# Ordering of the carrier writes on the Pool engine in the expert-row gather

A Trainium2 kernel in raw Bass, reviewed for correctness before it was run.

## The reference

~~~python
import numpy as np
import jax
import jax.numpy as jnp
def _softmax(x, axis=-1):
    return jax.nn.softmax(x, axis=axis)
def _gelu(x):
    return jax.nn.gelu(x, approximate=True)
def _silu(x):
    return jax.nn.silu(x)
def _sigmoid(x):
    return jax.nn.sigmoid(x)
def _layernorm(x, axis=-1, eps=1e-05):
    m = jnp.mean(x, axis=axis, keepdims=True)
    v = jnp.var(x, axis=axis, keepdims=True)
    return (x - m) / jnp.sqrt(v + eps)
def _scatter_add(tgt, idx, src, axis=0):
    return tgt.at[idx].add(src)
def _segment_sum(src, seg, n):
    return jax.ops.segment_sum(src, seg, n)
kernel_name = 'mk_decoder_postln_d1_seqx_r4_dc0676'
def setup_inputs(seed: int=0):
    np.random.seed(seed)
    _w = jnp.asarray
    def _rec_inputs():
        import jax
        import jax.numpy as jnp
        _rk = jax.random.key(seed)
        x = -0.000125 + 0.9999 * jax.random.normal(jax.random.fold_in(_rk, 1), (4, 512, 512), jnp.float32)
        _lenS = 512 - jax.random.randint(jax.random.fold_in(_rk, 7), (4,), 0, max(1, 512 // 4) + 1, jnp.int32)
        _lenS2 = 512 - jax.random.randint(jax.random.fold_in(_rk, 8), (4,), 0, max(1, 512 // 4) + 1, jnp.int32)
        _ctx_2048P = jax.random.normal(jax.random.fold_in(_rk, 11), (4, 16, 512), jnp.float32)
        _ctx_2048c = jax.random.dirichlet(jax.random.fold_in(_rk, 511), 0.3 * jnp.ones((16,), jnp.float32), (4, 512))
        _ctx_2048t = jnp.einsum('bsk,bkd->bsd', _ctx_2048c, _ctx_2048P)
        _ctx_2048t = _ctx_2048t * jax.lax.rsqrt(jnp.mean(jnp.square(_ctx_2048t)) + 1e-12) * 0.953939
        ctx_2048 = -0.00010331 + 0.999899 * (_ctx_2048t + 0.3 * jax.random.normal(jax.random.fold_in(_rk, 611), (4, 512, 512), jnp.float32))
        _validS = jnp.arange(512)[None, :] < _lenS[:, None]
        _validS2 = jnp.arange(512)[None, :] < _lenS2[:, None]
        _causal = jnp.tril(jnp.ones((512, 512), dtype=bool))
        mask_Bx1xS2_ff0 = jnp.where(jnp.ones((4, 1, 512), dtype=bool), 0.0, -1000000000.0).astype(jnp.float32)
        return (x, ctx_2048, mask_Bx1xS2_ff0)
    x, ctx_2048, mask_Bx1xS2_ff0 = _rec_inputs()
    def _L0_attn_setup():
        import jax, jax.numpy as jnp
        import numpy as np
        B, S, D = (4, 1024, 512)
        IDENTITY_WEIGHT = 0.5
        ROT_DIM = D // 2
        def _layernorm(x, gamma, beta, eps=1e-05):
            mu = jnp.mean(x, axis=-1, keepdims=True)
            var = jnp.var(x, axis=-1, keepdims=True)
            return (x - mu) * jax.lax.rsqrt(var + eps) * gamma + beta
        def _rotary(t, rot_dim, theta=10000.0):
            seq = t.shape[-2]
            inv_freq = 1.0 / theta ** (jnp.arange(0, rot_dim, 2, dtype=jnp.float32) / rot_dim)
            freqs = jnp.arange(seq, dtype=jnp.float32)[:, None] * inv_freq[None, :]
            freqs = jnp.repeat(freqs, 2, axis=-1)
            cos, sin = (jnp.cos(freqs), jnp.sin(freqs))
            t_rot, t_pass = (t[..., :rot_dim], t[..., rot_dim:])
            x1, x2 = (t_rot[..., 0::2], t_rot[..., 1::2])
            rot_half = jnp.stack([-x2, x1], axis=-1).reshape(t_rot.shape)
            return jnp.concatenate([t_rot * cos + rot_half * sin, t_pass], axis=-1)
        def _cos_sim(x):
            return x / jnp.linalg.norm(x, axis=-1, keepdims=True)
        key = jax.random.key(seed)
        ks = jax.random.split(key, 3)
        scale = 0.02
        return {'X': jax.random.normal(ks[0], (B, S, D), jnp.float32), 'W_in': jax.random.normal(ks[1], (D, 3 * D), jnp.float32) * scale, 'b_in': jnp.zeros((3 * D,), jnp.float32), 'W_out': jax.random.normal(ks[2], (D, D), jnp.float32) * scale, 'b_out': jnp.zeros((D,), jnp.float32), 'gamma': jnp.ones((D,), jnp.float32), 'beta': jnp.zeros((D,), jnp.float32)}
    _L0_attn_all = _L0_attn_setup()
    _L0_attn_in = {k: v for k, v in _L0_attn_all.items() if k in ('W_in', 'b_in', 'W_out', 'b_out', 'gamma', 'beta')}
    del _L0_attn_all
    def _L0_xattn_setup():
        import jax, jax.numpy as jnp
        import numpy as np
        FP8_E4M3_MAX = 448.0
        EPS = 1e-12
        def _fp8_quant_dequant(x):
            amax = jnp.max(jnp.abs(x))
            scale = FP8_E4M3_MAX / jnp.maximum(amax, EPS)
            q = jnp.clip(x * scale, -FP8_E4M3_MAX, FP8_E4M3_MAX).astype(jnp.float8_e4m3fn)
            return q.astype(jnp.float32) / scale
        key = jax.random.key(seed)
        k1, k2 = jax.random.split(key)
        B, M, K, N = (32, 128, 512, 512)
        inp = jax.random.normal(k1, (B, M, K), dtype=jnp.float32)
        weight = jax.random.normal(k2, (B, K, N), dtype=jnp.float32)
        bias = jnp.zeros((B, 1, N), dtype=jnp.float32)
        return {'input': inp, 'weight': weight, 'bias': bias}
    _L0_xattn_all = _L0_xattn_setup()
    _L0_xattn_in = {k: v for k, v in _L0_xattn_all.items() if k in ()}
    del _L0_xattn_all
    def _L0_ffn_setup():
        import jax, jax.numpy as jnp
        import numpy as np
        HIDDEN = 512
        INTER = 2048
        RETRIEVAL = 128
        NUM_EXPERTS = 1024
        NUM_KEYS = 64
        TOP_K = 8
        B, S = (4, 512)
        key = jax.random.key(seed)
        ks = jax.random.split(key, 8)
        sc = 0.02
        return {'hidden_states': jax.random.normal(ks[0], (B, S, HIDDEN), jnp.float32), 'W_q': jax.random.normal(ks[1], (HIDDEN, RETRIEVAL), jnp.float32) * sc, 'keys': jax.random.normal(ks[2], (2, RETRIEVAL // 2, NUM_KEYS), jnp.float32) * sc, 'down_embed': jax.random.normal(ks[3], (NUM_EXPERTS, HIDDEN), jnp.float32) * sc, 'up_embed': jax.random.normal(ks[4], (NUM_EXPERTS, HIDDEN), jnp.float32) * sc, 'gate_w': jax.random.normal(ks[5], (HIDDEN, INTER), jnp.float32) * sc, 'up_w': jax.random.normal(ks[6], (HIDDEN, INTER), jnp.float32) * sc, 'down_w': jax.random.normal(ks[7], (INTER, HIDDEN), jnp.float32) * sc}
    _L0_ffn_all = _L0_ffn_setup()
    _L0_ffn_in = {k: v for k, v in _L0_ffn_all.items() if k in ('W_q', 'keys', 'down_embed', 'up_embed', 'gate_w', 'up_w', 'down_w')}
    del _L0_ffn_all
    return {'x': x, 'ctx_2048': ctx_2048, 'mask_Bx1xS2_ff0': mask_Bx1xS2_ff0, 'L0_attn_W_in': _L0_attn_in['W_in'], 'L0_attn_b_in': _L0_attn_in['b_in'], 'L0_attn_W_out': _L0_attn_in['W_out'], 'L0_attn_b_out': _L0_attn_in['b_out'], 'L0_attn_gamma': _L0_attn_in['gamma'], 'L0_attn_beta': _L0_attn_in['beta'], 'L0_ffn_W_q': _L0_ffn_in['W_q'], 'L0_ffn_keys': _L0_ffn_in['keys'], 'L0_ffn_down_embed': _L0_ffn_in['down_embed'], 'L0_ffn_up_embed': _L0_ffn_in['up_embed'], 'L0_ffn_gate_w': _L0_ffn_in['gate_w'], 'L0_ffn_up_w': _L0_ffn_in['up_w'], 'L0_ffn_down_w': _L0_ffn_in['down_w']}
def reference(x, ctx_2048, mask_Bx1xS2_ff0, L0_attn_W_in, L0_attn_b_in, L0_attn_W_out, L0_attn_b_out, L0_attn_gamma, L0_attn_beta, L0_ffn_W_q, L0_ffn_keys, L0_ffn_down_embed, L0_ffn_up_embed, L0_ffn_gate_w, L0_ffn_up_w, L0_ffn_down_w):
    import jax
    import jax.numpy as jnp
    def _L0_attn_ref(X, W_in, b_in, W_out, b_out, gamma, beta):
        import jax, jax.numpy as jnp
        import numpy as np
        B, S, D = (4, 1024, 512)
        IDENTITY_WEIGHT = 0.5
        ROT_DIM = D // 2
        def _layernorm(x, gamma, beta, eps=1e-05):
            mu = jnp.mean(x, axis=-1, keepdims=True)
            var = jnp.var(x, axis=-1, keepdims=True)
            return (x - mu) * jax.lax.rsqrt(var + eps) * gamma + beta
        def _rotary(t, rot_dim, theta=10000.0):
            seq = t.shape[-2]
            inv_freq = 1.0 / theta ** (jnp.arange(0, rot_dim, 2, dtype=jnp.float32) / rot_dim)
            freqs = jnp.arange(seq, dtype=jnp.float32)[:, None] * inv_freq[None, :]
            freqs = jnp.repeat(freqs, 2, axis=-1)
            cos, sin = (jnp.cos(freqs), jnp.sin(freqs))
            t_rot, t_pass = (t[..., :rot_dim], t[..., rot_dim:])
            x1, x2 = (t_rot[..., 0::2], t_rot[..., 1::2])
            rot_half = jnp.stack([-x2, x1], axis=-1).reshape(t_rot.shape)
            return jnp.concatenate([t_rot * cos + rot_half * sin, t_pass], axis=-1)
        def _cos_sim(x):
            return x / jnp.linalg.norm(x, axis=-1, keepdims=True)
        Xn = _layernorm(X, gamma, beta)
        QKV = Xn @ W_in + b_in
        Q, K, V = jnp.split(QKV, 3, axis=-1)
        K = _rotary(K, ROT_DIM)
        V = _rotary(V, ROT_DIM)
        A = jnp.sum(_cos_sim(K) * _cos_sim(V), axis=-2)
        A = (1.0 - IDENTITY_WEIGHT) * A + IDENTITY_WEIGHT
        Y = A[:, None, :] * Q
        Y = Y @ W_out + b_out
        return Y + X
    def _L0_xattn_ref(input, weight, bias):
        import jax, jax.numpy as jnp
        import numpy as np
        FP8_E4M3_MAX = 448.0
        EPS = 1e-12
        def _fp8_quant_dequant(x):
            amax = jnp.max(jnp.abs(x))
            scale = FP8_E4M3_MAX / jnp.maximum(amax, EPS)
            q = jnp.clip(x * scale, -FP8_E4M3_MAX, FP8_E4M3_MAX).astype(jnp.float8_e4m3fn)
            return q.astype(jnp.float32) / scale
        x_dq = _fp8_quant_dequant(input)
        w_dq = _fp8_quant_dequant(weight)
        out = jnp.einsum('bmk,bkn->bmn', x_dq, w_dq)
        out = out + bias
        return out
    def _L0_ffn_ref(hidden_states, W_q, keys, down_embed, up_embed, gate_w, up_w, down_w):
        import jax, jax.numpy as jnp
        import numpy as np
        HIDDEN = 512
        INTER = 2048
        RETRIEVAL = 128
        NUM_EXPERTS = 1024
        NUM_KEYS = 64
        TOP_K = 8
        B, S = (4, 512)
        b, s, h = hidden_states.shape
        n = b * s
        queries = (hidden_states @ W_q).reshape(2, n, RETRIEVAL // 2)
        routing = jnp.einsum('tnd,tdk->tnk', queries, keys)
        scores2, idx2 = jax.lax.top_k(routing, TOP_K)
        sx, sy = (scores2[0], scores2[1])
        ix, iy = (idx2[0], idx2[1])
        all_scores = (sx[:, :, None] + sy[:, None, :]).reshape(n, TOP_K * TOP_K)
        all_idx = (ix[:, :, None] * NUM_KEYS + iy[:, None, :]).reshape(n, TOP_K * TOP_K)
        scores, pk = jax.lax.top_k(all_scores, TOP_K)
        indices = jnp.take_along_axis(all_idx, pk, axis=-1)
        de = down_embed[indices]
        ue = up_embed[indices]
        x = hidden_states.reshape(n, h)
        ew = jnp.einsum('nh,nkh->nk', x, de)
        ew = jax.nn.silu(ew) * jax.nn.softmax(scores, axis=-1)
        experts_states = jnp.einsum('nk,nkh->nh', ew, ue).reshape(b, s, h)
        mlp = jax.nn.silu(x @ gate_w) * (x @ up_w) @ down_w
        return mlp.reshape(b, s, h) + experts_states
    x = _layernorm(x + _L0_attn_ref(x, L0_attn_W_in, L0_attn_b_in, L0_attn_W_out, L0_attn_b_out, L0_attn_gamma, L0_attn_beta), axis=-1)
    x = _layernorm(x + _L0_xattn_ref(x, ctx_2048, mask_Bx1xS2_ff0), axis=-1)
    x = _layernorm(x + _L0_ffn_ref(x, L0_ffn_W_q, L0_ffn_keys, L0_ffn_down_embed, L0_ffn_up_embed, L0_ffn_gate_w, L0_ffn_up_w, L0_ffn_down_w), axis=-1)
    return x
_drawn_inputs = setup_inputs
def setup_inputs(seed=0):
    import zlib
    import numpy as np
    out = dict(_drawn_inputs(seed))
    spreads = {'L0_attn_b_in': (0.0, 0.1),
     'L0_attn_b_out': (0.0, 0.1),
     'L0_attn_gamma': (1.0, 0.553),
     'L0_attn_beta': (0.0, 0.392)}
    factors = {'L0_ffn_W_q': 8.0, 'L0_ffn_keys': 8.0, 'L0_ffn_down_embed': 8.0, 'L0_ffn_up_embed': 8.0}
    for name, (base, spread) in spreads.items():
        noise = np.random.default_rng([zlib.crc32(name.encode()), seed]).standard_normal(out[name].shape)
        drawn = base * np.exp(spread * noise) if base else spread * noise
        out[name] = jnp.asarray(drawn.astype(out[name].dtype))
    for name, factor in factors.items():
        out[name] = (out[name] * factor).astype(out[name].dtype)
    return out
~~~

## The kernel before

This version failed with a data race:

~~~text
RaceCondition: Single-core race (core 0)
WRITE(carrier2) without proper synchronization with prior op WRITE(carrier2) which is Pool instruction #136, but this WRITE is only synchronized with Pool instructions through #135.
Prior Instruction I-1944 :  PL TensorTensor wait:S[pick_done]>=R[Pool_tmp_1941] out=[dt.float32@carrier2_set:[[8, 1], [1, 1]]] in=[dt.float32@neg_half_set:[[8, 1], [1, 1]], dt.float32@neg_half_set:[[8, 1], [1, 1]]] op=AluOpType.mult 
Current Instruction I-2029 :  PL TensorTensor wait:S[pick_done]>=R[Pool_tmp_2026] out=[dt.float32@carrier2_set:[[8, 1], [1, 1]]] in=[dt.float32@neg_half_set:[[8, 1], [1, 1]], dt.float32@neg_half_set:[[8, 1], [1, 1]]] op=AluOpType.mult 
~~~

Parts that the change does not touch are left out, as marked.

~~~python
from contextlib import ExitStack
import numpy as np
import concourse.bass as bass
from concourse import mybir
F32 = mybir.dt.float32
F32R = mybir.dt.float32r
BF16 = mybir.dt.bfloat16
I32 = mybir.dt.int32
U32 = mybir.dt.uint32
ALU = mybir.AluOpType
ACT = mybir.ActivationFunctionType
AX = mybir.AxisListType
P = 128
B, S, D = 4, 512, 512
KC = D // P
NT = B * S // P
TB = S // P
ROT = D // 2
F = 2048
GF = 256
GC = GF // P
NG = F // GF
NE, NK, TOPK, DQ = 1024, 64, 8, 64
LN_EPS = 1e-5
# ... lines 25 to 27 left out
EXPONENT_BITS = 0x7F800000
RING = 8
BODY = 8
C_ID, C_MIX, C_IOTA, C_TRIG = 0, P, 4 * P, 4 * P + TOPK
C_ALL = C_TRIG + TB * 2 * P
# ... lines 33 to 59 left out
def decoder_layer(nc, x, ctx, mask, w_in, b_in, w_out, b_out, gamma, beta, w_q, keys, down_embed, up_embed,
                  gate_w, up_w, down_w, consts, out):
    x2_dram = nc.dram_tensor("x2_dram", (P, NT * D), F32, kind="Internal").ap()
    table_dram = nc.dram_tensor("table_dram", (NE, 2 * D), F32, kind="Internal").ap()
# ... lines 64 to 72 left out
    with ExitStack() as whole:
        def sem(name):
            return whole.enter_context(nc.semaphore(name))
        def keep(name, shape, dt):
            return whole.enter_context(nc.sbuf_tensor(name, shape, dt))
        gu = [whole.enter_context(nc.psum_tensor(f"gu{i}", [P, 512], F32)) for i in range(4)]
        ob = [whole.enter_context(nc.psum_tensor(f"ob{i}", [P, 512], F32)) for i in range(4)]
# ... lines 80 to 82 left out
        iota8 = keep("iota8", [P, TOPK], F32)
        neg_half = keep("neg_half", [P, 8], F32)
        ones_row = keep("ones_row", [1, P], F32)
        stat6 = keep("stat6", [P, TB, 6], F32)
# ... lines 87 to 105 left out
        with ExitStack() as first:
            def sb(name, shape, dt):
                return first.enter_context(nc.sbuf_tensor(name, shape, dt))
# ... lines 109 to 135 left out
            rsum = sb("rsum", [P, 8], F32)
            carrier = sb("carrier", [1, 1], F32)
            amul = sb("amul", [P, KC], F32)
            x_in = [sem(f"x_in{b}") for b in range(B)]
# ... lines 140 to 159 left out
            def _(sp):
# ... lines 161 to 202 left out
                sp.dma_start(table_dram[:, D:2 * D], up_embed).then_inc(table_in, 16)
            @block.gpsimd
            def _(pool):
                own = Steps(pool, s_psteps)
                nc.gpsimd.memset(neg_half[:], -0.5).then_inc(s_pool_const, 1)
                nc.gpsimd.memset(ones_row[:], 1.0).then_inc(s_pool_const, 1)
                pool.wait_ge(s_pool_const, 2)
                for b in range(B):
                    pool.wait_ge(var_ready, b + 1)
                    nc.gpsimd.tensor_tensor(rstd[:, b * TB:(b + 1) * TB], var_eps[:, b * TB:(b + 1) * TB], neg_half[:, 0:TB], ALU.pow).then_inc(rstd_ready, 1)
                def ctx_round(b):
                    pool.wait_ge(c_round, b + 1)
                    own.did(nc.gpsimd.tensor_tensor(stage[1][:], stage[1][:], stage[0][:], ALU.add))
                    own.wait()
                    nc.gpsimd.tensor_tensor(ctx_q[:, bass.ds(b * KC * D, KC * D)], stage[1][:], stage[0][:], ALU.subtract).then_inc(c_quant, 1)
                def batch(b, later):
                    for i in range(TB):
                        pool.wait_ge(xhat_done, TB * b + i + 1)
                        if not later and i == 0:
                            pool.wait_ge(bias_done, 1)
                        nc.gpsimd.tensor_tensor(tile(TB * b + i), tile(TB * b + i), half_bo[:], ALU.add).then_inc(xb_done, 1)
                    for i in range(TB):
                        pool.wait_ge(sq_done, 2 * (TB * b + i + 1))
                        if later or i >= 2:
                            pool.wait_ge(asum_mm, TB * b + i - 1)
                        own.did(nc.gpsimd.tensor_tensor(rnorm[:, i % 2], norm2[:, i % 2], neg_half[:, 0:2], ALU.pow))
                        own.wait()
                        nc.gpsimd.tensor_tensor(wgt[:, i % 2], rnorm[:, i % 2, 0:1], rnorm[:, i % 2, 1:2], ALU.mult).then_inc(wgt_ready, 1)
                    if later:
                        ctx_round(b - 1)
                    pool.wait_ge(var2_ready, b + 1)
                    if later:
                        pool.wait_ge(x1_done, TB * b)
                    nc.gpsimd.tensor_tensor(rstd2[:], var2[:], neg_half[:, 0:TB], ALU.pow).then_inc(rstd2_ready, 1)
                batch(0, False)
                loop_base = own.n
                own.base, own.n = 0, 0
                per = TB + 1
                with pool.Fori(1, B) as b:
                    own.base, own.n = loop_base + per * (b - 1), 0
                    batch(b, True)
# ... lines 244 to 291 left out
            def _(dve):
                own = Steps(dve, s_steps)
                def carry():
                    nc.vector.tensor_copy(carrier[:], neg_half[0:1, 0:1])
                def stats(src, dst6, dst2, n, looped):
                    if looped:
# ... lines 298 to 307 left out
                for c in range(KC):
                    nc.vector.tensor_copy(bet_all[:, c], bet[:, c:c + 1].broadcast_to([P, P])).then_inc(bet_ready, 1)
                own.did(nc.vector.tensor_scalar(half_bo[:], half_bo[:], 0.5, None, ALU.mult))
                def x_stats(b):
                    dve.wait_ge(x_in[b], 16)
                    stats(lambda i: tile(b * TB + i), stat6, lambda i: mv[:, b * TB + i], TB, False)
                    nc.vector.tensor_scalar(var_eps[:, b * TB:(b + 1) * TB], mv[:, b * TB:(b + 1) * TB, 1], LN_EPS, None, ALU.add).then_inc(var_ready, 1)
                def w_split(c):
                    dve.wait_ge(w_raw[c], 16)
                    dve.wait_ge(w_hi_done, c + 1)
                    nc.vector.scalar_tensor_tensor(w_lo[:, c, :], stage[c % 2][:, 0:3 * D], gam[:, c:c + 1], w_hi[:, c, :].bitcast(F32), ALU.mult, ALU.subtract).then_inc(w_lo_done, 1)
                x_stats(0)
                w_split(0)
# ... lines 321 to 337 left out
                def ctx_binade(b):
                    dve.wait_ge(c_y, b + 1)
                    own.did(nc.vector.tensor_scalar(stage[0][:].bitcast(U32), stage[1][:].bitcast(U32), EXPONENT_BITS, None, ALU.bitwise_and))
                    own.wait()
                    nc.vector.tensor_scalar(stage[0][:], stage[0][:], FP8_MIN_NORMAL, ROUND_TO_4_BITS, ALU.max, ALU.mult).then_inc(c_round, 1)
                def spread_scale(amax, n, dst, k):
                    own.did(nc.vector.tensor_reduce(amax1[:, 0:1], amax, AX.X, ALU.max))
# ... lines 345 to 352 left out
                    own.wait()
                    nc.vector.tensor_scalar(arow[0:1, 0:1], arow[0:1, 2:3], FP8_MAX, None, ALU.mult).then_inc(arow_done, 1)
                    dve.wait_ge(amax_b, 2 * k + 2)
                    nc.vector.tensor_copy(dst[:], ob[1][:, 0:2]).then_inc(scale_done, 1)
                def finish_x1(b):
                    dve.wait_ge(rstd2_ready, b + 1)
                    for i in range(TB):
                        own.did(nc.vector.tensor_scalar(tile(TB * b + i), tile(TB * b + i), mv2[:, i, 0:1], rstd2[:, i:i + 1], ALU.subtract, ALU.mult))
                        own.wait()
                        nc.vector.tensor_reduce(amax_x[:, bass.ds(TB * b + i, 1)], tile(TB * b + i), AX.X, ALU.max, apply_absolute_value=True).then_inc(x1_done, 1)
                def batch(b, later):
                    def normalise(i):
                        j = TB * b + i
                        if later or i >= 2:
                            dve.wait_ge(xt_mm, j - 1)
                        nc.vector.tensor_scalar(xhat[:, i % 2], tile(j), mv[:, bass.ds(j, 1), 0], rstd[:, bass.ds(j, 1)], ALU.subtract, ALU.mult).then_inc(xhat_done, 1)
                    def low(i):
                        dve.wait_ge(hi_done, TB * b + i + 1)
# ... lines 371 to 384 left out
                    for i in range(TB):
# ... lines 386 to 394 left out
                        dve.wait_ge(kv_out, j + 1)
                        own.did(nc.vector.tensor_tensor(both, k_t, v_t, ALU.mult))
                        own.did(nc.vector.tensor_tensor(cross[:].rearrange("p (n t) -> p n t", t=2), k_t[:, 0:ROT].rearrange("p (n t) -> p n t", t=2),
                                                        v_t[:, 0:ROT].rearrange("p (n t) -> p n t", t=2)[:, :, ::-1], ALU.mult))
                        own.wait()
                        cos2 = trig[:, i, 0].unsqueeze(2).broadcast_to([P, P, 2])
                        sin2 = trig[:, i, 1].unsqueeze(2).broadcast_to([P, P, 2])
                        own.did(nc.vector.tensor_tensor(cosp.rearrange("p (n t) -> p n t", t=2), both[:, 0:ROT].rearrange("p (n t) -> p n t", t=2), cos2, ALU.mult))
                        nc.vector.tensor_tensor(sinp.rearrange("p (n t) -> p n t", t=2), cross[:].rearrange("p (n t) -> p n t", t=2), sin2, ALU.mult).then_inc(prod_done, 1)
                        if i + 1 < TB:
                            dve.wait_ge(prod_done, j + 1)
# ... lines 406 to 411 left out
                    dve.wait_ge(mix_mm, b + 1)
                    nc.vector.tensor_scalar(amul[:], ob[1][:, 0:KC], 0.5, 0.5, ALU.mult, ALU.add).then_inc(amul_done, 1)
                    for c in range(KC):
                        dve.wait_ge(yhi_done, KC * b + c + 1)
                        if c == 0:
                            dve.wait_ge(amul_done, b + 1)
                        nc.vector.scalar_tensor_tensor(y_lo[:, c], qT[:, c], amul[:, c:c + 1], y_hi[:, c].bitcast(F32), ALU.mult, ALU.subtract).then_inc(ylo_done, 1)
                    for i in range(TB):
                        dve.wait_ge(att_mm, TB * b + i + 1)
                        dve.wait_ge(xb_done, TB * b + i + 1)
                        nc.vector.scalar_tensor_tensor(tile(TB * b + i), tile(TB * b + i), 2.0, ob[2 + i % 2][:], ALU.mult, ALU.add).then_inc(z_done, 1)
                    dve.wait_ge(z_done, TB * b + TB)
                    stats(lambda i: tile(TB * b + i), stat6, lambda i: mv2[:, i], TB, later)
# ... lines 425 to 439 left out
                dve.wait_ge(scale_done, 2)
                own.did(nc.vector.tensor_tensor(unscale[:], scale_x[:, 1:2], scale_c[:, 1:2], ALU.mult))
                own.wait()
                nc.vector.tensor_scalar(unscale[:], unscale[:], 1.0 / FP8_MAX, 1.0 / FP8_MAX, ALU.mult, ALU.mult).then_inc(scale_done, 1)
                first_steps.append(own.base + own.n)
            @block.tensor
# ... lines 446 to 505 left out
                    nc.tensor.matmul(ob[1][:, 2:4], ident[:], rsum[:, 2:4], start=False, stop=True, skip_group_check=True).then_inc(mix_mm, 1)
                    if not later:
                        pe.wait_ge(wo_lo_done, 1)
                    for i in range(TB):
                        if i == 0:
                            pe.wait_ge(ylo_done, KC * b + KC)
                        if i >= 2:
                            pe.wait_ge(z_done, TB * b + i - 1)
                        for k in range(KC):
                            last = three(ob[2 + i % 2][:], y_hi[:, k, i * P:(i + 1) * P], y_lo[:, k, i * P:(i + 1) * P], wo_hi[:, k], wo_lo[:, k], k == 0, k == KC - 1)
                        last.then_inc(att_mm, 1)
                    if not later:
                        spread(0)
                pe.wait_ge(bet_ready, KC)
                for k in range(KC):
                    pe.wait_ge(w_raw[k], 16)
                    for n in range(2):
                        nc.tensor.matmul(gu[n][:], bet_all[:, k], stage[k % 2][:, (1 + n) * D:(2 + n) * D], start=(k == 0), stop=(k == KC - 1))
                    for c in range(KC):
                        last = nc.tensor.matmul(ob[2][:, c:c + 1], stage[k % 2][:, c * P:(c + 1) * P], bet[:, k:k + 1], start=(k == 0 and c == 0), stop=(k == KC - 1 and c == KC - 1), skip_group_check=True)
                    last.then_inc(bias_mm, 1)
                pe.wait_ge(s_const, 64)
                pe.wait_ge(s_pool_const, 2)
                pe.wait_ge(bias_done, 1)
                pe.wait_ge(w_lo_done, KC)
                batch(0, False)
                with pe.Fori(1, B) as b:
                    batch(b, True)
                spread(1)
        with ExitStack() as second:
            def sb(name, shape, dt):
                return second.enter_context(nc.sbuf_tensor(name, shape, dt))
            x2_hi = sb("x2_hi", [P, KC, NT * P], F32R)
            x2_lo = sb("x2_lo", [P, KC, NT * P], F32R)
            gate_s = [[sb(f"gate_{h}{s}", [P, KC, GF], F32R) for h in ("hi", "lo")] for s in range(2)]
            up_s = [[sb(f"up_{h}{s}", [P, KC, GF], F32R) for h in ("hi", "lo")] for s in range(2)]
            down_s = [[sb(f"down_{h}{s}", [P, GC, D], F32R) for h in ("hi", "lo")] for s in range(2)]
            wq_s = [down_s[1][h][:, 0, :].rearrange("p (c n) -> p c n", c=KC) for h in range(2)]
            w_stage = [sb(f"w_stage{i}", [P, KC * GF], F32) for i in range(2)]
            mid = [sb(f"mid{c}", [P, 512], F32) for c in range(GC)]
            h_hi = sb("h_hi", [P, GC, 512], F32R)
            h_lo = sb("h_lo", [P, GC, 512], F32R)
            scratch = sb("scratch", [P, 4 * 2 * D], F32)
            x2_tok = [sb(f"x2_tok{i}", [P, D], F32) for i in range(2)]
            last_row = sb("last_row", [P, 2 * D], F32)
            carrier = sb("carrier2", [1, TOPK], F32)
            junk2 = sb("junk2", [P, D], BF16)
            key_sb = sb("key_sb", [P, 2, NK], F32)
            route8 = sb("route8", [P, TB, 2, TOPK], F32)
            route_i = sb("route_i", [P, TB, 2, TOPK], U32)
            best = sb("best", [P, NT, TOPK], F32)
            pick = sb("pick", [P, NT, TOPK], F32)
            prob = sb("prob", [P, NT, TOPK + 1], F32)
            pick_i = sb("pick_i", [P, NT, TOPK], I32)
            row_i = [sb(f"row_i{i}", [P, TOPK], I32) for i in range(2)]
            denom = sb("denom", [P, NT], F32)
            dots = sb("dots", [P, 2, TOPK + 1], F32)
            gates = sb("gates", [P, 2, TOPK + 1], F32)
            coef = sb("coef", [P, 2, TOPK + 1], F32)
            y_q = [scratch[:, i * D:(i + 1) * D] for i in range(2)]
            m_q = [scratch[:, (2 + i) * D:(3 + i) * D] for i in range(2)]
            x_q = scratch[:, 4 * D:6 * D].bitcast(BF16).rearrange("p (t c n) -> p t c n", t=TB, c=KC)
            mask_row = scratch[:, 6 * D:7 * D]
            ctx_f32 = ctx_q[:].bitcast(F32)
            qT = ctx_f32[:, 0:NT * P]
            routing = ctx_f32[:, NT * P:2 * NT * P].rearrange("p (t s k) -> p t s k", t=NT, s=2)
            pairs = scratch[:, 0:TB * NK].rearrange("p (t a b) -> p t a b", t=TB, a=TOPK)
            chosen = scratch[:, TB * NK:2 * TB * NK].rearrange("p (t a b) -> p t a b", t=TB, a=TOPK)
            at_u = scratch[:, 2 * TB * NK:2 * TB * NK + 3 * TB * TOPK].bitcast(U32).rearrange("p (w t a) -> p w t a", w=3, t=TB)
            at_f = scratch[:, 3 * TB * NK:3 * TB * NK + 2 * TB * TOPK].rearrange("p (w t a) -> p w t a", w=2, t=TB)
            sel_f = scratch[:, 4 * TB * NK:4 * TB * NK + 4 * TB * TOPK].rearrange("p (w t a) -> p w t a", w=4, t=TB)
            rows = [ctx_f32[:, k * 2 * D:(k + 1) * 2 * D] for k in range(4)] + [scratch[:, k * 2 * D:(k + 1) * 2 * D] for k in range(4)]
            mask_in, w_in_s, key_in, x2_out, row_in, x2_in = sem("mask_in"), [sem("w_in0"), sem("w_in1")], sem("key_in"), [sem(f"x2_out{b}") for b in range(B)], sem("row_in"), [sem("x2_in0"), sem("x2_in1")]
            x1t_mm, y_done, q_done, xm_done, cross_mm, z2_done, v3_ready, r3_ready, x2_done, x2t_mm, h2_done, l2_done = (
                sem(n) for n in ("x1t_mm", "y_done", "q_done", "xm_done", "cross_mm", "z2_done", "v3_ready", "r3_ready", "x2_done", "x2t_mm", "h2_done", "l2_done"))
            whi_done, wlo_done = sem("whi_done"), sem("wlo_done")
            gate_mm, up_mm, silu_done, mid_done, hhi_done, hlo_done, down_mm, acc_done = (
                sem(n) for n in ("gate_mm", "up_mm", "silu_done", "mid_done", "hhi_done", "hlo_done", "down_mm", "acc_done"))
            query_mm, query_out, route_mm, route_out, soft_in, exp_done = (sem(n) for n in ("query_mm", "query_out", "route_mm", "route_out", "soft_in", "exp_done"))
            idx_ready, row_got, dot_done, gate_done, coef_done, pick_done = sem("idx_ready"), [sem(f"row_got{k}") for k in range(TOPK)], sem("dot_done"), sem("gate_done"), sem("coef_done"), sem("pick_done")
            rows_clear = sem("rows_clear")
            var_out, rstd_out, y_out, stored = sem("var_out"), sem("rstd_out"), sem("y_out"), sem("stored")
            block = second.enter_context(nc.Block())
            def tile(j):
                return xall[:, bass.ds(j * D, D)]
            def load_index(g, r):
                return 3 * g + r + 1 if not isinstance(g, int) or g else r
            LOOP_TILES, LAST_TILES = 6, NT - 2 * 6
            def slots(tiles, n):
                order = [(t, k) for t in range(tiles) for k in range(TOPK + 1)]
                return [order[len(order) * s // n:len(order) * (s + 1) // n] for s in range(n)]
            LOOP_SLOTS = slots(LOOP_TILES, GC * BODY)
            LAST_SLOTS = slots(LAST_TILES, GC * TB) + [[]] * (GC * TB)
            @block.sync
            def _(sp):
                def load_w(m, g, r):
                    if not isinstance(m, int) or m >= 2:
                        sp.wait_ge(whi_done, m - 1)
                        sp.wait_ge(wlo_done, m - 1)
                    half = w_stage[(load_slot(m))]
                    if r == 3:
                        sp.dma_start(half[:, 0:KC * P].rearrange("p (c n) -> p c n", c=KC), w_q_v).then_inc(w_in_s[load_slot(m)], 16)
                    elif r == 2:
                        sp.dma_start(half[:].rearrange("p (c n) -> p c n", c=GC), down_v[:, bass.ds(g, 1)].squeeze(1)).then_inc(w_in_s[load_slot(m)], 16)
                    else:
                        sp.dma_start(half[:].rearrange("p (c n) -> p c n", c=KC), (gate_v, up_v)[r][:, :, bass.ds(g * GF, GF)]).then_inc(w_in_s[load_slot(m)], 16)
                slot_now = [0]
                def load_slot(m):
                    return slot_now[0] % 2
                def load(m, g, r):
                    load_w(m, g, r)
                    slot_now[0] += 1
                def load_mask(b):
                    if b:
                        sp.wait_ge(xm_done, TB * b)
                    sp.dma_start(mask_row, mask[b, 0].partition_broadcast(P)).then_inc(mask_in, 16)
                def store_x2(b):
                    sp.wait_ge(x2_done, TB * (b + 1))
                    sp.dma_start(x2_dram[:, b * TB * D:(b + 1) * TB * D], xall[:, b * TB * D:(b + 1) * TB * D]).then_inc(x2_out[b], 16)
                def load_x2(t, par):
                    if not isinstance(t, int) or t >= 2:
                        sp.wait_ge(dot_done, (TOPK + 1) * (t - 1))
                    sp.dma_start(x2_tok[par][:], x2_dram[:, bass.ds(t * D, D)]).then_inc(x2_in[par], 16)
                load_mask(0)
                load(0, 0, 0)
                load(1, 0, 1)
                for half in range(2):
                    for s in range(2):
                        sp.dma_start(key_sb[half * DQ:(half + 1) * DQ, s], keys[s]).then_inc(key_in, 16)
                sp.wait_ge(table_in, 32)
                sp.dma_start(last_row[:], table_dram[NE - 1].partition_broadcast(P)).then_inc(row_in, 16)
                load(2, 0, 2)
                load(3, 0, 3)
                load_mask(1)
                store_x2(0)
                load(4, 1, 0)
                load_mask(2)
                store_x2(1)
                load(5, 1, 1)
                load_mask(3)
                store_x2(2)
                load(6, 1, 2)
                store_x2(3)
                for b in range(B):
                    sp.wait_ge(x2_out[b], 16)
                load_x2(0, 0)
                load_x2(1, 1)
                for r in range(3):
                    load(load_index(2, r), 2, r)
                def body(gg, tiles, t0, last):
                    queue = [("w", g, r) for g in range(1 if last else 2) for r in range(3)]
                    more = [t for t in range(tiles) if not last or t + 2 < tiles]
                    while queue or more:
                        if queue:
                            _, g, r = queue.pop(0)
                            load(load_index(2 * gg + 1 + g, r), 2 * gg + 1 + g, r)
                        if more:
                            t = more.pop(0)
                            load_x2(t0 + t + 2, t % 2)
                start = slot_now[0]
                with sp.Fori(1, 3) as gg:
                    body(gg, LOOP_TILES, (gg - 1) * LOOP_TILES, False)
                assert (slot_now[0] - start) % 2 == 0
                body(3, LAST_TILES, 2 * LOOP_TILES, True)
                for b in range(B):
                    for k in range(2):
                        sp.wait_ge(y_out, TB * b + 2 * k + 2)
                        j = TB * b + 2 * k
                        sp.dma_start(out_tiles[b, k], xall[:, j * D:(j + 2) * D]).then_inc(stored, 16)
                sp.wait_ge(stored, 16 * 2 * B)
            def parts(g_set, r):
                return (gate_s[g_set], up_s[g_set], down_s[g_set], wq_s)[r]
            def flat(ap, r):
                return ap.rearrange("p c n -> p (c n)") if r == 3 else ap[:].rearrange("p c n -> p (c n)")
            def stage_of(r, slot):
                return w_stage[slot][:, 0:KC * P] if r == 3 else w_stage[slot][:]
            def slot_parity(ahead, r):
                return (3 * (1 + ahead) + r + 1) % 2
            @block.gpsimd
            def _(pool):
                own = Steps(pool, s_psteps)
                own.base, own.n = 0, (TB + 1) * (B - 1) + TB + 1
                def low_w(m, g_set, r, slot):
                    pool.wait_ge(whi_done, m + 1)
                    hi, lo = parts(g_set, r)
                    nc.gpsimd.tensor_tensor(flat(lo, r), stage_of(r, slot), flat(hi, r).bitcast(F32), ALU.subtract).then_inc(wlo_done, 1)
                def low_h(n, c):
                    pool.wait_ge(hhi_done, GC * n + c + 1)
                    nc.gpsimd.tensor_tensor(h_lo[:, c], mid[c][:], h_hi[:, c].bitcast(F32), ALU.subtract).then_inc(hlo_done, 1)
                def add_mask(b):
                    pool.wait_ge(mask_in, 16 * (b + 1))
                    for i in range(TB):
                        pool.wait_ge(x1t_mm, TB * b + i + 1)
                        nc.gpsimd.tensor_tensor(tile(TB * b + i), tile(TB * b + i), mask_row, ALU.add).then_inc(xm_done, 1)
                def power(b):
                    pool.wait_ge(v3_ready, b + 1)
                    if b:
                        pool.wait_ge(x2_done, TB * b)
                    nc.gpsimd.tensor_tensor(rstd2[:], var2[:], neg_half[:, 0:TB], ALU.pow).then_inc(r3_ready, 1)
                def gather(t, k, par):
                    if k == 0:
                        pool.wait_ge(idx_ready, t + 1)
                    if not isinstance(t, int) or t >= 1:
                        pool.wait_ge(pick_done, (TOPK + 1) * (t - 1) + k + 1)
                        nc.gpsimd.tensor_tensor(carrier[0:1, k:k + 1], neg_half[0:1, 0:1], neg_half[0:1, 0:1], ALU.mult)
                    nc.gpsimd.indirect_dma_start(rows[k], None, table_dram[:, :], bass.IndirectOffsetOnAxis(ap=row_i[par][:, k:k + 1], axis=0),
                                                 bounds_check=NE - 1, oob_is_err=False).then_inc(row_got[k], 16)
                add_mask(0)
                low_w(0, 0, 0, 0)
                low_w(1, 0, 1, 1)
                power(0)
                low_w(2, 0, 2, 0)
                low_w(3, 0, 3, 1)
                add_mask(1)
                power(1)
                low_h(0, 0)
                low_h(0, 1)
                add_mask(2)
                power(2)
                low_w(4, 1, 0, 0)
                low_h(1, 0)
                low_h(1, 1)
                add_mask(3)
                power(3)
                low_w(5, 1, 1, 1)
                low_h(2, 0)
                low_h(2, 1)
                low_w(6, 1, 2, 0)
                low_h(3, 0)
                low_h(3, 1)
                for n in range(TB, BODY):
                    low_h(n, 0)
                    low_h(n, 1)
                    if n > TB:
                        r = n - TB - 1
                        low_w(load_index(2, r), 0, r, load_index(2, r) % 2)
                pool.wait_ge(idx_ready, 1)
                for k in range(TOPK):
                    nc.gpsimd.memset(rows[k], 0.0).then_inc(rows_clear, 1)
                pool.wait_ge(rows_clear, TOPK)
                for k in range(TOPK):
                    gather(0, k, 0)
                def body(gg, plan, t0, last):
                    for n in range(BODY):
                        for c in range(GC):
                            low_h(BODY * gg + n, c)
                            s = GC * n + c
                            if c == 1 and n % TB and not (last and n > TB):
                                r, ahead = n % TB - 1, n // TB
                                m = load_index(2 * gg + 1 + ahead, r)
                                low_w(m, (1 + ahead) % 2, r, slot_parity(ahead, r))
                            if s:
                                follow(plan[s - 1], t0, last)
                    follow(plan[GC * BODY - 1], t0, last)
                def follow(picks, t0, last):
                    for t, k in picks:
                        if k < TOPK and not (last and t == LAST_TILES - 1):
                            gather(t0 + t + 1, k, (t + 1) % 2)
                with pool.Fori(1, 3) as gg:
                    body(gg, LOOP_SLOTS, (gg - 1) * LOOP_TILES, False)
                body(3, LAST_SLOTS, 2 * LOOP_TILES, True)
                for b in range(B):
                    pool.wait_ge(var_out, b + 1)
                    if b:
                        pool.wait_ge(y_out, TB * b)
                    nc.gpsimd.tensor_tensor(rstd2[:], var2[:], neg_half[:, 0:TB], ALU.pow).then_inc(rstd_out, 1)
            @block.scalar
            def _(act):
                def high_w(m, g, g_set, r, slot):
                    act.wait_ge(w_in_s[slot], 16 * ((m - slot) // 2 + 1) if isinstance(m, int) else w_count(m, slot))
                    if r == 3 or (isinstance(g, int) and g < 2):
                        if r == 2 and g == 1:
                            act.wait_ge(query_mm, B)
                    elif r == 2:
                        act.wait_ge(down_mm, TB * TB * (g - 1))
                    else:
                        act.wait_ge(up_mm, GC * TB * (g - 1))
                    hi = parts(g_set, r)[0]
                    nc.scalar.activation(flat(hi, r), stage_of(r, slot), ACT.Copy).then_inc(whi_done, 1)
                def w_count(m, slot):
                    return 8 * (m - slot) + 16
                def scaled(b):
                    for i in range(TB):
                        j = TB * b + i
                        act.wait_ge(x1t_mm, j + 1)
# ... lines 791 to 867 left out
            def _(dve):
                own = Steps(dve, s_steps)
                own.base, own.n = 0, first_steps[0]
                def quantise(b):
                    for i in range(TB):
# ... lines 873 to 878 left out
                        own.wait()
                        own.did(nc.vector.tensor_scalar(m, m, FP8_MIN_NORMAL, ROUND_TO_4_BITS, ALU.max, ALU.mult))
                        own.wait()
                        own.did(nc.vector.tensor_tensor(y, y, m, ALU.add))
                        own.wait()
                        nc.vector.tensor_tensor(x_q[:, i].rearrange("p c n -> p (c n)"), y, m, ALU.subtract).then_inc(q_done, 1)
                def residual(b):
                    for i in range(TB):
                        j = TB * b + i
                        dve.wait_ge(cross_mm, j + 1)
                        dve.wait_ge(xm_done, j + 1)
                        nc.vector.scalar_tensor_tensor(tile(j), ob[i][:], unscale[:], tile(j), ALU.mult, ALU.add).then_inc(z2_done, 1)
                    dve.wait_ge(z2_done, TB * b + TB)
                    norm_stats(lambda i: tile(TB * b + i), v3_ready)
# ... lines 893 to 900 left out
                def normalise(b, have, done):
                    dve.wait_ge(have, b + 1)
                    for i in range(TB):
                        nc.vector.tensor_scalar(tile(TB * b + i), tile(TB * b + i), mv2[:, i, 0:1], rstd2[:, i:i + 1], ALU.subtract, ALU.mult).then_inc(done, 1)
                def low_x2(b):
                    for i in range(TB):
# ... lines 907 to 909 left out
                def middle(n, c):
                    dve.wait_ge(silu_done, GC * n + c + 1)
                    dve.wait_ge(up_mm, GC * n + c + 1)
                    nc.vector.tensor_tensor(mid[c][:], gu[2 * c + 1][:], mid[c][:], ALU.mult).then_inc(mid_done, 1)
                def accumulate(n, tb, first=False):
                    if first:
# ... lines 916 to 921 left out
                def route(g):
# ... lines 923 to 949 left out
                    for s in range(2):
                        own.did(nc.vector.tensor_tensor(chosen, at_f[:, s].unsqueeze(3).broadcast_to(wide), iota8[:].unsqueeze(1).unsqueeze(1).broadcast_to(wide), ALU.is_equal))
                        own.wait()
                        own.did(nc.vector.tensor_tensor(chosen, chosen, sel_f[:, s].unsqueeze(2).broadcast_to(wide), ALU.mult))
                        own.wait()
                        own.did(nc.vector.tensor_reduce(sel_f[:, 2 + s], chosen, AX.X, ALU.add))
                        own.wait()
                    own.did(nc.vector.scalar_tensor_tensor(pick[:, ts], sel_f[:, 2], float(NK), sel_f[:, 3], ALU.mult, ALU.add))
                    own.did(nc.vector.tensor_tensor(prob[:, ts, 0:TOPK], best[:, ts], best[:, ts, 0:1].broadcast_to([P, TB, TOPK]), ALU.subtract))
                    own.wait()
# ... lines 960 to 962 left out
                def probabilities():
# ... lines 964 to 970 left out
                    own.wait()
                    own.did(nc.vector.tensor_tensor(prob[:, :, 0:TOPK], prob[:, :, 0:TOPK], denom[:].unsqueeze(2).broadcast_to([P, NT, TOPK]), ALU.mult))
                    own.wait()
                    own.did(nc.vector.tensor_tensor(best[:], prob[:, :, 0:TOPK], pick[:], ALU.mult))
                    own.wait()
                    own.did(nc.vector.tensor_tensor(prob[:, :, 0:TOPK], prob[:, :, 0:TOPK], best[:], ALU.subtract))
# ... lines 977 to 980 left out
                def dot(t, body_t, k, last):
# ... lines 982 to 989 left out
                    if not isinstance(t, int) or t or k:
                        dve.wait_ge(dot_done, (TOPK + 1) * t + k)
                    nc.vector.tensor_tensor_reduce(out=junk2[:], in0=x2_tok[par][:], in1=row[:, 0:D], scale=1.0, scalar=0.0, op0=ALU.mult, op1=ALU.add,
                                                   accum_out=dots[:, par, k:k + 1]).then_inc(dot_done, 1)
                def x2_count(t, par):
                    return 8 * (t - par) + 16
                def add_expert(t, body_t, k):
# ... lines 997 to 999 left out
                    if not isinstance(t, int) or t or k:
                        dve.wait_ge(pick_done, pos)
                    nc.vector.scalar_tensor_tensor(tile(t), row[:, D:2 * D], coef[:, body_t % 2, k:k + 1], tile(t), ALU.mult, ALU.add).then_inc(pick_done, 1)
                def experts(picks, t0, last):
                    for a, (t, k) in enumerate(picks):
# ... lines 1005 to 1194 left out
_INS = ["x", "ctx_2048", "mask_Bx1xS2_ff0", "L0_attn_W_in", "L0_attn_b_in", "L0_attn_W_out", "L0_attn_b_out", "L0_attn_gamma",
        "L0_attn_beta", "L0_ffn_W_q", "L0_ffn_keys", "L0_ffn_down_embed", "L0_ffn_up_embed", "L0_ffn_gate_w", "L0_ffn_up_w", "L0_ffn_down_w"]
def kernel(**inputs):
# ... lines 1198 to 1203 left out
    for name in _INS:
        a = _np.ascontiguousarray(inputs[name])
        arrays[f"in_{name}"] = a
        args.append(nc.dram_tensor(f"in_{name}", a.shape, _mybir.dt.from_np(a.dtype), kind="ExternalInput").ap())
    arrays["shape_constants"] = shape_constants()
    args.append(nc.dram_tensor("shape_constants", (P, C_ALL), F32, kind="ExternalInput").ap())
    args.append(nc.dram_tensor("out_0", (B, S, D), F32, kind="ExternalOutput").ap())
# ... lines 1211 to 1214 left out
~~~

## The change

The expert-row gather issues one small Pool multiply into a column of `carrier2` before its indirect DMA, so that the wait on `pick_done` sits on a compute instruction. The change gives these writes a semaphore of their own, `carried`. Every gather, tile 0 included, increments it once. Every gather from tile 1 on waits for all earlier increments, so that a column is rewritten only after its previous write has completed.

~~~diff
--- before.py
+++ after.py
@@ -582,9 +582,9 @@
             gate_mm, up_mm, silu_done, mid_done, hhi_done, hlo_done, down_mm, acc_done = (
                 sem(n) for n in ("gate_mm", "up_mm", "silu_done", "mid_done", "hhi_done", "hlo_done", "down_mm", "acc_done"))
             query_mm, query_out, route_mm, route_out, soft_in, exp_done = (sem(n) for n in ("query_mm", "query_out", "route_mm", "route_out", "soft_in", "exp_done"))
             idx_ready, row_got, dot_done, gate_done, coef_done, pick_done = sem("idx_ready"), [sem(f"row_got{k}") for k in range(TOPK)], sem("dot_done"), sem("gate_done"), sem("coef_done"), sem("pick_done")
-            rows_clear = sem("rows_clear")
+            rows_clear, carried = sem("rows_clear"), sem("carried")
             var_out, rstd_out, y_out, stored = sem("var_out"), sem("rstd_out"), sem("y_out"), sem("stored")
             block = second.enter_context(nc.Block())
             def tile(j):
                 return xall[:, bass.ds(j * D, D)]
@@ -706,9 +706,10 @@
                     if k == 0:
                         pool.wait_ge(idx_ready, t + 1)
                     if not isinstance(t, int) or t >= 1:
                         pool.wait_ge(pick_done, (TOPK + 1) * (t - 1) + k + 1)
-                        nc.gpsimd.tensor_tensor(carrier[0:1, k:k + 1], neg_half[0:1, 0:1], neg_half[0:1, 0:1], ALU.mult)
+                        pool.wait_ge(carried, TOPK * t + k)
+                    nc.gpsimd.tensor_tensor(carrier[0:1, k:k + 1], neg_half[0:1, 0:1], neg_half[0:1, 0:1], ALU.mult).then_inc(carried, 1)
                     nc.gpsimd.indirect_dma_start(rows[k], None, table_dram[:, :], bass.IndirectOffsetOnAxis(ap=row_i[par][:, k:k + 1], axis=0),
                                                  bounds_check=NE - 1, oob_is_err=False).then_inc(row_got[k], 16)
                 add_mask(0)
                 low_w(0, 0, 0, 0)
~~~

## The check

The check is the build for the chip, then a run in the instruction-level simulator with its race detector on. The run must end, and the outputs must be finite and agree with the reference within bounds. The ways it can end:

A. it passes
B. a data race: two accesses to the same memory (SBUF, PSUM or DRAM) that nothing orders, a PSUM bank conflict among them
C. a semaphore race: a wait that different increments can meet, or an increment or clear that is not ordered with a wait and can change what the wait sees
D. deadlock or hang: instructions wait on each other for ever, whether the build finds the cycle, the simulator stops, or the run times out
E. NaN or inf turns up in an output or on the way
F. wrong values: finite, but they differ from the reference by more than the check allows
G. a read of memory that was never written or still holds another tile's data, or an access out of bounds
H. the build refuses the kernel: no space, an operand or instruction that the hardware rules do not allow, or a check of the builder such as low-precision accumulation
I. the chip stops the program with an error

## The review, before the run

**`carrier2`, the reported race.** Only Pool touches it, in `gather`. The Trainium skill's "GPSIMD Engine Reference" says consecutive Pool instructions do not form a barrier, so the second write of a column needs a completion wait. The new code adds `pool.wait_ge(carried, TOPK * t + k)` and `.then_inc(carried, 1)`.

- Tile 0 makes 8 unwaited writes to 8 distinct columns, leaving `carried` at 8.
- Gather (1,0) waits for 8, (1,1) for 9 and (2,0) for 16. Each value equals the number of carrier writes already issued, so each wait covers every earlier write.
- This needs t-major, k-ascending order without gaps. `slots` lists (t,k) in that order and `follow` drops only k = 8 and the last tile.
- Trip gg=1 gathers tiles 1..6, gg=2 tiles 7..12, and the tail 13..15. The total is 16 × 8 = 128 increments, and the last wait is 8·15+7 = 127.

Moving the multiply outside the `if` is essential. Without tile 0's eight increments, (1,0) would wait for 8 with `carried` at 0 and hang. The wait depends only on earlier Pool instructions, so it closes no cycle with another engine.

**Semaphore legality.** `carried` has one incrementing engine and one waiting engine, the same one, as with `s_psteps`. Nothing clears it. Only 59 or so semaphores are visible in the second part, and one more is unlikely to matter. `TOPK * t + k` has the same form as the existing symbolic `pick_done` count.

**Several waits before one instruction.** At k = 0 there are now three: `idx_ready`, `pick_done` and `carried`. Two register-valued waits in a row already occur in the first part, at `sq_done` and `asum_mm`. The `pick_done` wait still precedes the multiply and the DMA.

**Tile 0.** The new multiply reads `neg_half`, which Pool waited for through `s_pool_const`. The `rows_clear` and `idx_ready` waits still precede the gather.

**`rows[k]`.** Gather (t,k) waits for `pick_done` ≥ 9(t−1)+k+1, which is add_expert(t−1,k). That instruction comes after the row's dot and its `row_got[k]`, so both the earlier DMA write and the DVE reads are ordered. Rows skipped by the bounds check hold zeros or an older row, so they stay finite.

**`x2_tok`.** The load of tile t waits for `dot_done` ≥ 9(t−1), which is every dot of tile t−2. `x2_count` = 8(t−par)+16 matches one increment of 16 per load. The loads cover tiles 2..7, 8..13, and 14 and 15.

**Weights and `h_lo`.** `slot_parity` matches m mod 2, because 6gg is even and each loop trip makes six loads. `low_w` follows `whi_done`, which from group 2 on follows `up_mm` or `down_mm` in `high_w`. The last body loads only group 7.

**`rstd2` at the end.** Pool waits for `var_out` and then `y_out` ≥ TB·b, the same shape as `power`, which had already executed. The output stores wait for `y_out`, and the final 128 on `stored` is 8 × 16.

**Least trust.** The old run stopped where a carrier column was written a second time, which the schedule puts around gather (2,0). The steady state from tile 2, the second trip and the tail may never have run under the detector. In those stretches the accumulation and `add_expert` both update `tile(t)` on the Vector engine, and `coef`, `gates` and `dots` reuse a parity. Many waits for these are in omitted lines. The visible `dot_done` and `pick_done` chains cover `junk2` and consecutive expert adds. One accumulate/expert overlap on tile 0 probably ran before the old failure. Numerics carry some risk from top-k near-ties, although the split-precision matmuls are made for that.

No increment is missing and no shared column is left unordered in the changed code. The remaining risk is in the hidden loop parts.

Chances: A 0.61, B 0.15, C 0.04, D 0.05, E 0.02, F 0.08, G 0.02, H 0.02, I 0.01.

Forecast: A.

## The result

The version passed the check.

## Why

The earlier run decides what had to change. The two Pool multiplies named there are each printed with one wait, on `pick_done`. That semaphore is raised by `add_expert` on the Vector engine. The old carrier write had no `.then_inc`, so it signalled no completion of its own. The tool found the later write synchronised "through #135", one short of the earlier write at #136.

**The carrier columns.** The new order has two halves. The multiply ends in `.then_inc(carried, 1)`, and gathers from tile 1 on first execute `pool.wait_ge(carried, TOPK * t + k)`.

- Tile 0 adds 8.
- Gather (1,0) waits for 8, (1,1) for 9 and (2,0) for 16. Each value is the number of carrier writes issued before it, so all of them must have completed.
- The two loop trips make 2 × 6 × 8 = 96 writes and the tail makes 3 × 8 = 24. With tile 0 that is 128, and the last wait asks for 8·15 + 7 = 127.

The formula also needs gathers in ascending (t, k) order without gaps. `slots` lists them that way, and `follow` drops only k = 8 and the step after the last tile.

**Tile 0.** Its eight multiplies have no `carried` wait, and the run accepts them. They write eight different columns, `carrier[0:1, k:k + 1]`. This also suggests that the old conflict was on one column written twice, although the printed access pattern shows no offset.

**Small slips (all not run).**

- With the multiply left inside the `if`, tile 0 adds nothing. Gather (1,0) would then wait for 8 with `carried` at 0, and Pool would hang.
- With `+ 1` on the wait, gather (1,0) would wait for its own increment and hang.
- With the increment but no wait, nothing would order the second write of a column, as in the old run.
- The smaller wait `TOPK * (t - 1) + k + 1` asks only for as many increments as there are writes up to the column's previous one. Whether the detector would accept it is open.

**`rows[k]`.** The `pick_done` wait still precedes the multiply and the indirect DMA. Its value 9(t−1)+k+1 marks the end of `add_expert` for tile t−1 and the same k. That instruction reads the row, so the next gather cannot overwrite it early. Part of the reading side is omitted above.

**No new cycle.** `carried` is raised and awaited on Pool only, and every wait on it refers to instructions earlier on that engine. The `pick_done` wait was already there.

**Numbers.** The multiply's result is not read in any visible line. The change therefore adds ordering and eight small multiplies and leaves the visible arithmetic alone.

**What is not settled.** The old run stopped at its first report, so it says little about the code behind it. The pass covers the rest for this schedule and these inputs, but it does not show how much margin the omitted waits in `dot`, `add_expert` and `accumulate` have. No run separates the two halves of the change.

## On a chip

The pass leaves open whether top-k near-ties keep the outputs within the bounds on the chip. How the chip treats gather rows skipped by `oob_is_err=False`, the `row_got` count included, rests on nothing shown.

## The review in hindsight

The forecast was right. The step that decided it was the count of `carried`: "Each value equals the number of carrier writes already issued, so each wait covers every earlier write", followed by the total of 128 against a last wait of 127. The review also checked the order that the formula needs, in `slots` and `follow`. It saw why the multiply had to leave the `if`: without tile 0's increments, gather (1,0) would hang.

It placed the remaining risk in the stretch behind the old failure, which the earlier run could not vouch for. That was a fair place for the 0.15 on a further race, since many waits there are omitted.

One figure was loose. "59 or so" semaphores is 58 when the visible declarations of the second part are counted, `carried` included. Nothing hung on it. The review's appeal to the Pool cores was also wider than its source: the page speaks of partitions that a different core wrote, while these columns all lie on partition 0, so the need for the wait rests on the race report.

## What to carry to other kernels

When a repeated write on one engine is reported as a race, check whether the write signals its own completion; a wait on another engine's semaphore orders it only if the awaited increment itself comes after this write's completion. The Trainium skill's "GPSIMD Engine Reference" says that consecutive Pool instructions do not synchronise the cores with each other; the columns here lie on one core's partition, so in this case it was the detector that asked for the order. When an increment and a wait are added, count the increments made before the first wait, including iterations that skip the wait, and then carry the count through every loop trip and the tail.
